# A change to a kernel

A Trainium2 kernel in Tile. Each change is traced through the code before it is run; then its result is given, and at the end why.

## The kernel

This version passes the check below. Parts that the changes do not touch are left out, as marked.

~~~python
from collections import deque
from contextlib import ExitStack, nullcontext
import concourse.bass as bass
import concourse.tile as tile
from concourse import mybir
from concourse.bass import ds
from concourse._compat import with_exitstack
F32 = mybir.dt.float32
F16 = mybir.dt.float16
BF16 = mybir.dt.bfloat16
I32 = mybir.dt.int32
U32 = mybir.dt.uint32
U16 = mybir.dt.uint16
AF = mybir.ActivationFunctionType
ALU = mybir.AluOpType
AX = mybir.AxisListType
PSUM = bass.MemoryType.PSUM
DRAM = bass.MemoryType.DRAM
D = 512
S = 512
E = 16
I = 192
WS = 64.0
IWS = 1.0 / WS
SPAN = 64.0
XW = 1024 + 4 * E
SGW = 2 * I + E
GRP = 8
FIRST = 2
RATE = 0.67
C_ID = 0
C_ESEG = C_ID + 128
C_J = C_ESEG + 16
C_LI = C_J + 16
C_SH = C_LI + 16
C_UT = C_SH + 16
C_TOT = C_UT + 128
P_BLK = 0
P_COL = P_BLK + 128
P_BQ = P_COL + 8
P_BK = P_BQ + 32
P_S1 = P_BK + 32
P_S2 = P_S1 + 128
P_TOT = P_S2 + 128
def geometry(nb):
    ntok = nb * S
    seg = ntok + 128
    ntile = (4 * ntok) // 128 + E - 1
    return ntok, seg, ntile
@with_exitstack
def body(ctx, tc, x, wqkv, memn, mw, rw, ebias, wgu, wdn, sgu, sdn, cst, pst, tio, out, dbg=None, nb=8):
    nc = tc.nc
    NTOK, SEG, NT = geometry(nb)
    NROW = E * SEG + 128
    con = ctx.enter_context(tc.tile_pool(name="con", bufs=1))
    dr = ctx.enter_context(tc.tile_pool(name="dr", bufs=1, space=DRAM))
    cs = con.tile([128, C_TOT], F32, name="cs")
    ident = cs[:, C_ID : C_ID + 128]
    mhalf = con.tile([128, 4], F32, name="mhalf")
    nc.vector.memset(mhalf, -0.5)
    half = con.tile([128, 2], F32, name="half")
    nc.vector.memset(half, 0.5)
    cmx = con.tile([128, 1], F32, name="cmx")
    nc.vector.memset(cmx, 0.0)
    xp_d = dr.tile([NTOK, D], F32, name="xp_d")
    q_d = dr.tile([nb, 4, 512, 512], F16, name="q_d")
    k_d = dr.tile([nb, 512, 512], F16, name="k_d")
    v_d = dr.tile([nb, 128, 4, 2, 128], F32, name="v_d")
    xs_d = dr.tile([NROW, XW], U16, name="xs_d")
    dn_d = dr.tile([E, 128, 1536], F16, name="dn_d")
    ld = ctx.enter_context(tc.tile_pool(name="ld", bufs=2))
    def load(b, qg, g):
        kt = ld.tile([128, 2, 512], F16, name="kt")
        nc.sync.dma_start(kt, k_d[b, g * 256 : (g + 1) * 256, :].rearrange("(j p) n -> p j n", p=128))
        qt = ld.tile([128, 2, 512], F16, name="qt")
        nc.sync.dma_start(qt, q_d[b, qg, g * 256 : (g + 1) * 256, :].rearrange("(j p) n -> p j n", p=128))
        vt = ld.tile([128, 4, 128], F32, name="vt")
        nc.sync.dma_start(vt, v_d[b, :, :, g, :])
        return kt, qt, vt
    def layernorm_stats(pool, src, n, tag):
        st = pool.tile([128, n, 6], F32, name=f"st{tag}")
        mv = pool.tile([128, n, 2], F32, name=f"mv{tag}")
        rs = pool.tile([128, n], F32, name=f"rs{tag}")
        for i in range(n):
            nc.vector.bn_stats(st[:, i, :], src[:, i, :])
            nc.vector.bn_aggr(mv[:, i, :], st[:, i, :])
        nc.gpsimd.tensor_scalar(rs, mv[:, :, 1], 1e-5, None, ALU.add)
        nc.gpsimd.tensor_tensor(rs, rs, mhalf[:, 0:n], ALU.pow)
        return mv, rs
    with ExitStack() as c0:
        w0 = c0.enter_context(tc.tile_pool(name="w0", bufs=1))
        a2 = c0.enter_context(tc.tile_pool(name="a2", bufs=2))
        a3 = c0.enter_context(tc.tile_pool(name="a3", bufs=3))
        pp = c0.enter_context(tc.tile_pool(name="pp", bufs=4, space=PSUM))
        pn = c0.enter_context(tc.tile_pool(name="pn", bufs=2, space=PSUM))
        pa = c0.enter_context(tc.tile_pool(name="pa", bufs=2, space=PSUM))
        x4s, xTs = {}, {}
        def load_x(b, n):
            x4s[b] = a3.tile([128, 4, 512], F32, name="x4", bufs=4)
            for t in range(0, 4, n):
                r0 = b * S + t * 128
                nc.sync.dma_start(
                    x4s[b][:, t : t + n, :], x[r0 : r0 + n * 128, :].rearrange("(t p) d -> p t d", p=128)
                )
        def normalize(b, t):
            if t == 0:
                xTs[b] = a2.tile([128, 8, 512], F16, name="xT")
            x4, xT = x4s[b], xTs[b]
            mv, rs = layernorm_stats(a3, x4[:, t : t + 1, :], 1, "0")
            xn = a2.tile([128, 512], F32, name="xn")
            row = a3.tile([128, 1024], F16, name="row")
            if b == 0:
                nc.vector.tensor_scalar(xn, x4[:, t, :], mv[:, 0, 0:1], rs[:, 0:1], ALU.subtract, ALU.mult)
            else:
                nc.vector.tensor_scalar(mv[:, 0, 0:1], mv[:, 0, 0:1], -1.0, None, ALU.mult)
                nc.gpsimd.tensor_scalar(xn, x4[:, t, :], mv[:, 0, 0:1], rs[:, 0:1], ALU.add, ALU.mult)
            nc.vector.tensor_copy(row[:, 0:512], xn)
            eng = nc.vector if (b, t) == (0, 3) else nc.gpsimd
            eng.tensor_tensor(row[:, 512:1024], xn, row[:, 0:512], ALU.subtract)
            nc.sync.dma_start_transpose(xT[:, :, t * 128 : (t + 1) * 128], row)
        load_x(0, 1)
        for t in range(4):
            normalize(0, t)
        wh = w0.tile([128, 4, 768], F16, name="wh")
        wl = w0.tile([128, 4, 768], F16, name="wl")
        for c in range(4):
            wf = a2.tile([128, 768], F32, name="wf")
            nc.scalar.dma_start(wf, wqkv[c * 128 : (c + 1) * 128, :])
            nc.scalar.activation(wh[:, c, :], wf, AF.Copy, scale=WS)
            nc.vector.scalar_tensor_tensor(wl[:, c, :], wf, WS, wh[:, c, :], ALU.mult, ALU.subtract)
        if nb > 1:
            load_x(1, 4)
        nc.sync.dma_start(cs, cst)
        pc = w0.tile([128, P_TOT], F32, name="pc")
        nc.sync.dma_start(pc, pst)
        ut16 = con.tile([128, 128], F16, name="ut16")
        nc.vector.tensor_copy(ut16, cs[:, C_UT : C_UT + 128])
        ones16 = con.tile([128, 128], F16, name="ones16")
        nc.vector.memset(ones16, 1.0)
        mwc = con.tile([128, 1], F32, name="mwc")
        nc.sync.dma_start(mwc, mw.partition_broadcast(128))
        wcol = con.tile([128, 1], F32, name="wcol")
# ... lines 143 to 145 left out
        vscale = con.tile([128, 1], F32, name="vscale")
        nc.vector.tensor_scalar(vscale, wcol, -IWS, IWS, ALU.mult, ALU.add)
        mm = w0.tile([128, 129], F32, name="mm")
        nc.sync.dma_start(mm, memn)
        nc.vector.tensor_scalar(mm[:, 0:128], mm[:, 0:128], wcol, None, ALU.mult)
        kst = [w0.tile([128, 512], F16, name=f"kst{i}") for i in range(2)]
        vst = [w0.tile([128, 4, 8, 32], F32, name=f"vst{i}") for i in range(2)]
        zero = w0.tile([128, 512], F16, name="zero")
        nc.vector.memset(zero, 0.0)
        for i in range(2):
            nc.vector.memset(vst[i], 0.0)
            nc.vector.memset(vst[i][:, :, :, 16:17], 1.0)
        qlp = []
        for g in range(4):
            q2 = w0.tile([128, 2, 512], F16, name=f"qlp{g}")
            nc.vector.tensor_scalar(q2[:, 1, :], zero, pc[:, P_COL + 4 + g : P_COL + 5 + g], None, ALU.add)
            qlp.append(q2)
        blk = w0.tile([128, 64], BF16, name="blk")
        nc.vector.tensor_copy(blk, pc[:, P_BQ : P_BQ + 64])
        def project(ps, xT, f0):
            terms = [(wh, c, k) for c in range(4) for k in (c, 4 + c)] + [(wl, c, c) for c in range(4)]
            for n, (w, c, k) in enumerate(terms):
                nc.tensor.matmul(ps, w[:, c, f0 : f0 + 128], xT[:, k, :], start=n == 0, stop=n == 11)
        def memory_part(b, g, sg):
            x4 = x4s[b]
            for th2 in range(2):
                am = pa.tile([128, 2, 129], F32, name="am")
                for t2 in range(2):
                    t = 2 * th2 + t2
                    nc.tensor.matmul(am[:, t2, :], sg[:, t * 128 : (t + 1) * 128], mm, start=True, stop=True)
                rd = a3.tile([128, 2], F32, name="rd")
                nc.vector.reciprocal(rd, am[:, :, 128])
                for t2 in range(2):
                    xc = x4[:, 2 * th2 + t2, g * 128 : (g + 1) * 128]
                    nc.vector.scalar_tensor_tensor(xc, am[:, t2, 0:128], rd[:, t2 : t2 + 1], xc, ALU.mult, ALU.add)
            if g == 3:
                nc.gpsimd.dma_start(xp_d[b * S : (b + 1) * S, :].rearrange("(t p) d -> p t d", p=128), x4)
        held, after = deque(), deque()
        for b in range(nb):
            x4, xT = x4s[b], xTs[b]
            kv = k_d[b].rearrange("(f t) n -> f t n", t=4)
            kp = pp.tile([128, 512], F32, name="pj")
            project(kp, xT, 512)
            kh = a2.tile([128, 512], F16, name="kh")
            kl = a2.tile([128, 512], F16, name="kl")
            kb = a2.tile([128, 1], F32, name="kb")
            nc.scalar.activation(kh, kp, AF.Copy, scale=IWS, accum_out=kb)
            nc.vector.tensor_scalar(kb, kb, kb, 1.0 / (S * S), ALU.mult, ALU.mult)
            nc.vector.scalar_tensor_tensor(kl, kp, IWS, kh, ALU.mult, ALU.subtract)
            sqk = a2.tile([128, 512], BF16, name="sqk")
# ... lines 196 to 199 left out
            for g in range(4):
                qp = pp.tile([128, 512], F32, name="pj")
                project(qp, xT, g * 128)
                if after:
                    after.popleft()()
                qh = a2.tile([128, 512], F16, name="qh")
                ql = qlp[g]
                nc.scalar.activation(qh, qp, AF.Copy, scale=IWS)
                nc.vector.scalar_tensor_tensor(ql[:, 0, :], qp, IWS, qh, ALU.mult, ALU.subtract)
                sq = a2.tile([128, 512], BF16, name="sq", bufs=5)
                nc.scalar.activation(sq, qp, AF.Square, scale=IWS)
                sqs.append(sq)
                if g == 0 and b + 2 < nb:
                    load_x(b + 2, 4)
                if b + 1 < nb:
                    normalize(b + 1, g)
                qv = q_d[b, g].rearrange("(f t) n -> f t n", t=4)
                nc.scalar.dma_start(qv[:, 0:2, :], qh.unsqueeze(1).to_broadcast([128, 2, 512]))
                nc.sync.dma_start(qv[:, 2:4, :], ql)
                ex = a2.tile([128, 512], F32, name="ex")
                th = a2.tile([128, 512], F32, name="th")
                sg = a3.tile([128, 512], F32, name="sg", bufs=4)
                nc.scalar.activation(ex, qp, AF.Exp, scale=IWS)
                nc.scalar.activation(th, qp, AF.Relu, scale=-IWS)
                nc.scalar.activation(sg, qp, AF.Relu, scale=IWS)
                nc.scalar.activation(th, th, AF.Tanh, scale=-0.5)
                nc.vector.scalar_tensor_tensor(ex, ex, 1.0, th, ALU.add, ALU.mult)
                nc.vector.scalar_tensor_tensor(ex, ex, 2.0, th, ALU.add, ALU.mult)
                nc.gpsimd.tensor_tensor(sg, sg, ex, ALU.add)
                held.append((b, g, sg))
                if len(held) > 2:
                    memory_part(*held.popleft())
            vs = vst[b % 2]
            vp = pp.tile([128, 4, 128], F32, name="pj")
            for t in range(4):
# ... lines 235 to 241 left out
            nc.scalar.activation(
                vs[:, :, :, 0:16], vp[:].rearrange("p t (h d) -> p t h d", h=8), AF.Copy, scale=vscale
            )
            nc.scalar.dma_start(v_d[b].rearrange("p t g n -> p (t g n)"), vs[:].rearrange("p t h d -> p (t h d)"))
            nrm = pn.tile([128, 512], F32, name="nrm")
            for g in range(4):
                lead = blk[:, 0:32]
                nc.tensor.matmul(nrm[32 * g : 32 * g + 32, :], lead, sqs[g], start=True, stop=g > 0)
            nc.tensor.matmul(nrm[0:32, :], blk[:, 32:64], sqk, start=False, stop=True)
            nx = a2.tile([128, 1], F32, name="nx")
            nc.vector.reduce_max(nx, nrm, AX.X)
            def bound(b=b, nx=nx, kb=kb, kv=kv):
                qk = pn.tile([128, 3], F32, name="nrm")
# ... lines 255 to 257 left out
                qc = a2.tile([128, 4], F32, name="qc")
                nc.vector.tensor_copy(qc[:, 2:3], qk[:, 0:1])
                nc.vector.tensor_scalar(qc[:, 0:2], qk[:, 1:3], qc[:, 2:3], None, ALU.mult)
                nc.gpsimd.tensor_tensor(qc[:, 0:2], qc[:, 0:2], half, ALU.pow)
                nc.vector.tensor_tensor(qc[:, 2:3], qc[:, 0:1], qc[:, 1:2], ALU.add)
                nc.vector.tensor_tensor(cmx, cmx, qc[:, 2:3], ALU.max)
# ... lines 264 to 266 left out
                kc = kst[b % 2]
                nc.gpsimd.tensor_scalar(kc, zero, qc[:, 3:4], None, ALU.add)
                nc.sync.dma_start(kv[:, 3, :], kc)
            after.append(bound)
        memory_part(*held.popleft())
        after.popleft()()
        while held:
            memory_part(*held.popleft())
        first = load(0, 0, 0)
        cp = pn.tile([1, 128], F32, name="nrm")
        nc.tensor.transpose(cp, cmx, ident)
        fl = con.tile([1, 2], F32, name="fl")
        fli = con.tile([1, 1], I32, name="fli")
# ... lines 280 to 283 left out
    with tc.If(tight < 1):
        with ExitStack() as cg:
            gp = cg.enter_context(tc.tile_pool(name="gp", bufs=2))
            gs = cg.enter_context(tc.tile_pool(name="gs", bufs=4, space=PSUM))
            gt = cg.enter_context(tc.tile_pool(name="gt", bufs=2, space=PSUM))
            for b in range(nb):
                kt = gp.tile([128, 4, 512], F16, name="gk")
                nc.sync.dma_start(kt, k_d[b].rearrange("(j p) n -> p j n", p=128))
                for g in range(4):
                    qt = gp.tile([128, 4, 512], F16, name="gq")
                    nc.sync.dma_start(qt, q_d[b, g].rearrange("(j p) n -> p j n", p=128))
                    mt = gt.tile([8, 512], F32, name="mt")
                    for t in range(4):
                        mx = gp.tile([128, 8], F32, name="mx")
                        for h in range(8):
                            j, r = h // 2, 64 * (h % 2)
                            sp = gs.tile([128, 512], F32, name="sp")
# ... lines 301 to 305 left out
                    m2 = gp.tile([8, 2, 512], F16, name="m2")
                    nc.vector.tensor_scalar(m2[:, 0, :], mt, -1.0 / 64.0, None, ALU.mult)
                    nc.vector.scalar_tensor_tensor(m2[:, 1, :], mt, -1.0 / 64.0, m2[:, 0, :], ALU.mult, ALU.subtract)
                    rows = q_d[b, g].rearrange("(h r) n -> h r n", r=64)
                    nc.sync.dma_start(rows[:, 19, :], m2[:, 0, :])
                    nc.sync.dma_start(rows[:, 23, :], m2[:, 1, :])
            nc.sync.dma_start(first[1], q_d[0, 0, 0:256, :].rearrange("(j p) n -> p j n", p=128))
    wp = ctx.enter_context(tc.tile_pool(name="wp", bufs=1))
    gu = wp.tile([128, E * 3072], F16, name="gu")
    sg_w = wp.tile([128, 4 * 2 * SGW], F16, name="sg_w")
    sd_w = wp.tile([128, 1536], F16, name="sd_w")
    eb = wp.tile([128, 16], F32, name="eb")
    msum = wp.tile([128, 16], F16, name="msum")
    nc.vector.memset(msum, 0.0)
    ids = wp.tile([128, NTOK // 128], I32, name="ids")
    nc.gpsimd.iota(ids, [[128, NTOK // 128]], base=0, channel_multiplier=1)
    fidx = wp.tile([128, 1], I32, name="fidx")
    nc.gpsimd.iota(fidx, [[0, 1]], base=NTOK, channel_multiplier=1)
    tis = wp.tile([16, NT], F32, name="tis")
    done = wp.tile([16, 1], F32, name="done")
    nc.vector.memset(done, 0.0)
    li16 = wp.tile([16, 16], F16, name="li16")
    nc.vector.tensor_copy(li16, cs[0:16, C_LI : C_LI + 16])
    one16 = wp.tile([16, 1], F32, name="one16")
    nc.vector.memset(one16, 1.0)
    sm = ctx.enter_context(tc.tile_pool(name="sm", bufs=2))
    tf = ctx.enter_context(tc.tile_pool(name="tf", bufs=4))
    rt = ctx.enter_context(tc.tile_pool(name="rt", bufs=3))
    fill_d = dr.tile([128, XW], U16, name="fill_d")
    def behind(ins):
        return nullcontext() if ins is None else tc.issue_after(ins.ins)
    def free_of(ins, others, why):
        for o in others:
            tc.declare_no_dep(ins.ins, o.ins, reason=why)
    row_writes, row_reads, out_adds, out_writes = [], [], [], []
    ROWS = "other rows of the sorted buffer"
    OUTS = "other rows of the output"
    def ffn_up(ps, xt, wt, w, reg=None):
        n = 0
        for c in range(4):
            for xk, wo in ((c, 0), (c, 1), (4 + c, 0)):
                o = (2 * c + wo) * w
                rhs = wt[:, o : o + w] if reg is None else wt[:, ds(reg + o, w)]
                m = nc.tensor.matmul(ps, xt[:, xk, :], rhs, start=n == 0, stop=n == 11)
                n += 1
        return m
    def ffn_turn(pst, h):
        pt = pst.tile([128, 256], F32, name="m")
        nc.tensor.transpose(pt[:, 0:128], h[:, 0:128], ident)
        nc.tensor.transpose(pt[:, 128:256], h[:, 128:256], ident)
        hh = sm.tile([128, 256], F16, name="hh")
        hl = sm.tile([128, 256], F16, name="hl")
        nc.scalar.activation(hh, pt, AF.Copy)
        nc.vector.tensor_tensor(hl, pt, hh, ALU.subtract)
        return hh, hl
    def ffn_down(psy, hh, hl, wt):
        py = psy.tile([128, 512], F32, name="m")
# ... lines 363 to 370 left out
        ):
            nc.tensor.matmul(py, l, wt[0:r, o : o + 512], start=i == 0, stop=i == 4)
        return py
    def glu(ps, table):
        h = sm.tile([128, 256], F32, name="h")
        if table:
            nc.scalar.activation(h[:, 0:192], ps[:, 0:192], AF.Silu, scale=IWS)
            nc.vector.scalar_tensor_tensor(h[:, 0:192], ps[:, 192:384], IWS, h[:, 0:192], ALU.mult, ALU.mult)
        else:
            nc.scalar.activation(h[:, 0:192], ps[:, 0:192], AF.Tanh, scale=0.5 * IWS)
            nc.vector.scalar_tensor_tensor(h[:, 0:192], h[:, 0:192], 1.0, ps[:, 0:192], ALU.add, ALU.mult)
            nc.vector.scalar_tensor_tensor(h[:, 0:192], ps[:, 192:384], 0.5 * IWS * IWS, h[:, 0:192], ALU.mult, ALU.mult)
        nc.vector.tensor_copy(h[:, 192:256], h[:, 128:192])
        return h
    class List:
        def __init__(self, n, final):
            self.n, self.final, self.regs = n, final, {}
        def count(self, psm):
            ct = psm.tile([16, 1], F32, name="m")
            nc.tensor.matmul(ct, msum, ones16[:, 0:1], start=True, stop=True)
            ci = sm.tile([16, 1], I32, name="ci", bufs=1)
            nc.vector.tensor_scalar(ci, ct, 127.0 if self.final else 0.0, None, ALU.add)
            nc.vector.tensor_scalar(ci, ci, 7, None, ALU.arith_shift_right)
            self.av = av = sm.tile([16, 1], F32, name="av", bufs=1)
            nc.vector.tensor_tensor(av, ci, done, ALU.subtract)
            self.av16 = sm.tile([16, 1], F16, name="av16", bufs=1)
            nc.vector.tensor_copy(self.av16, av)
        def ends(self, psm):
            av, n = self.av, self.n
            cu = psm.tile([16, 2], F32, name="m")
            nc.tensor.matmul(cu[:, 0:1], li16, self.av16, start=True, stop=True)
            nc.tensor.matmul(cu[:, 1:2], cs[0:16, C_SH : C_SH + 16], done, start=True, stop=True)
            cus = sm.tile([16, 2], F32, name="cus", bufs=1)
            nc.vector.tensor_copy(cus, cu)
            self.af = sm.tile([16, n], F32, name="af", bufs=1)
            nc.vector.tensor_scalar(self.af, tis[:, 0:n], cus[:, 0:1], None, ALU.is_ge)
            self.bc = sm.tile([16, 1], F32, name="bc", bufs=1)
            nc.vector.tensor_tensor(self.bc, cus[:, 1:2], av, ALU.subtract)
            nc.vector.tensor_scalar(self.bc, self.bc, 128.0, float(SEG), ALU.mult, ALU.add)
            self.cus = cus
        def rows(self, psm):
            av, n = self.av, self.n
            er = psm.tile([1, 2, n], F32, name="m")
            nc.tensor.matmul(er[:, 0, :], one16, self.af, start=True, stop=True)
            nc.tensor.matmul(er[:, 1, :], self.bc, self.af, start=True, stop=True)
            self.ei = sm.tile([1, n], I32, name="ei")
            nc.vector.tensor_scalar(self.ei, er[:, 0, :], float(E - 1), None, ALU.min)
            d0 = sm.tile([1, 1], F32, name="d0", bufs=1)
            nc.vector.tensor_scalar(d0, done[0:1, :], 128.0, None, ALU.mult)
            bf = sm.tile([1, n], F32, name="bf", bufs=1)
            nc.vector.scalar_tensor_tensor(bf, tis[0:1, 0:n], 128.0, er[:, 1, :], ALU.mult, ALU.add)
            self.bi = sm.tile([1, n], I32, name="bi")
            nc.vector.tensor_scalar(self.bi, bf, d0, float(E * SEG), ALU.add, ALU.min)
            if not self.final:
                dt = sm.tile([16, 1], F32, name="dt", bufs=1)
                nc.vector.tensor_tensor(dt, av, self.cus[:, 0:1], ALU.subtract)
                nc.vector.tensor_scalar(dt, dt, float(n), 0.0, ALU.add, ALU.max)
                nc.vector.tensor_tensor(dt, dt, av, ALU.min)
                nc.vector.tensor_tensor(done, done, dt, ALU.add)
        def values(self, what, engine, t, top):
            g = t // GRP
            key = (what, engine, g)
            if key not in self.regs:
                src = self.ei if what == "e" else self.bi
                with behind(last.get(engine)):
                    _, v = nc.values_load_multi_w_load_instructions(
# ... lines 437 to 442 left out
                self.regs[key] = v
            return self.regs[key][t - g * GRP]
    last = {}
    queue = deque()
    pipe = {"cur": None}
    SP, ACT, PE = mybir.EngineType.SP, mybir.EngineType.Activation, mybir.EngineType.PE
    class Page:
        def __init__(self, lst, t, nw, no):
            self.lst, self.t, self.nw, self.no, self.stage = lst, t, nw, no, 0
        def load(self, stage):
            if stage >= 1 and self.stage < 1:
                base = self.lst.values("b", SP, self.t, E * SEG)
                ev = self.lst.values("e", SP, self.t, E - 1)
                self.xr = rt.tile([128, 8, 128], F16, name="xr")
                i1 = nc.sync.dma_start_transpose(self.xr.bitcast(U16), xs_d[ds(base, 128), 0:1024])
                self.mt = rt.tile([128, 4], U16, name="mt", bufs=8)
                i2 = nc.sync.dma_start(self.mt, xs_d[ds(base, 128), ds(ev * 4 + 1024, 4)])
                last[SP] = i2
                for i in (i1, i2):
                    free_of(i, row_writes[self.nw :], ROWS)
                    row_reads.append(i)
                self.stage = 1
            if stage >= 2 and self.stage < 2:
                ea = self.lst.values("e", ACT, self.t, E - 1)
                self.wt = rt.tile([128, 1536], F16, name="dw")
                last[ACT] = nc.scalar.dma_start(self.wt, dn_d[ds(ea, 1)].rearrange("o p n -> (o p) n"))
                self.stage = 2
        def up(self, psm, table):
            ep = self.lst.values("e", PE, self.t, E - 1)
            ps = psm.tile([128, 384], F32, name="m")
            last[PE] = ffn_up(ps, self.xr, gu, 384, ep * 3072)
            self.h = glu(ps, table)
        def store(self, py):
            y = tf.tile([128, 512], F32, name="f32t")
            nc.vector.tensor_scalar(y, py, self.mt[:, 0:2].bitcast(F32), None, ALU.mult)
            i = nc.gpsimd.indirect_dma_start(
                out,
                bass.IndirectOffsetOnAxis(ap=self.mt[:, 2:4].bitcast(U32), axis=0),
# ... lines 481 to 485 left out
            )
            free_of(i, out_writes[self.no :], OUTS)
            out_adds.append(i)
    def advance(u, psu, pst, psy, table):
        if u is not None:
            u.load(2)
        c = pipe["cur"]
        if c is not None:
            hh, hl = ffn_turn(pst, c.h)
        if u is not None:
            u.up(psu, table)
        if c is not None:
            c.store(ffn_down(psy, hh, hl, c.wt))
        for d, nxt in enumerate(list(queue)[0:2]):
            nxt.load(2 - d)
        pipe["cur"] = u
    cuts = {b: 16 * (b + 1) - 15 for b in range(FIRST, nb - 1)}
    cuts = {b: n - cuts.get(b - 1, 0) for b, n in cuts.items()}
    n_last = NT - sum(cuts.values())
    with ExitStack() as c1:
        at = c1.enter_context(tc.tile_pool(name="at", bufs=2))
        pb = c1.enter_context(tc.tile_pool(name="pb", bufs=3))
        x1p = c1.enter_context(tc.tile_pool(name="x1p", bufs=4))
        ps_s = c1.enter_context(tc.tile_pool(name="ps_s", bufs=2, space=PSUM))
        ps_v = c1.enter_context(tc.tile_pool(name="ps_v", bufs=1, space=PSUM))
        ps_m = c1.enter_context(tc.tile_pool(name="ps_m", bufs=3, space=PSUM))
        wst = c1.enter_context(tc.tile_pool(name="wst", bufs=1))
        wloads, wjobs, wlate = deque(), deque(), deque()
        def stage(parts, n):
            box = []
            def fetch():
                t = wst.tile([128, 768], F32, name="stg", bufs=3)
                for p0, src in parts:
                    if len(src.shape) == 3:
                        d = t[:, 0 : n * src.shape[1]].rearrange("p (c n) -> p c n", n=n)
                        nc.sync.dma_start(d, src)
                    else:
                        nc.sync.dma_start(t[p0 : p0 + src.shape[0], 0:n], src)
                box.append(t)
            wloads.append(fetch)
            return box
        def split(box, o, n, hi, lo, p0=0, then=None):
            def job():
                src = box[0][:, o : o + n]
                nc.gpsimd.tensor_scalar(hi(), src, WS, 0.0, ALU.mult, ALU.add)
                def rest():
                    h = lo() if p0 else hi()
                    nc.vector.scalar_tensor_tensor(lo(), src[p0:128, :], WS, h, ALU.mult, ALU.subtract)
                    if then is not None:
                        then()
                return rest
            wjobs.append((job, o == 0))
        def add_up(src, dst, w, n0, n):
            per = min(4, 768 // n)
            for c0 in range(0, 4, per):
                box = stage([(0, src[c0 * 128 : (c0 + per) * 128, :].rearrange("(c p) n -> p c n", p=128))], n)
                for c in range(c0, c0 + per):
                    o = 2 * c * w + n0
                    hi, lo = dst[:, o : o + n], dst[:, o + w : o + w + n]
                    split(box, (c - c0) * n, n, lambda hi=hi: hi, lambda lo=lo: lo)
        def add_down(src, keep, then):
            w = []
            def tile():
                if not w:
                    w.append(keep if keep is not None else wst.tile([128, 1536], F16, name="w16"))
                return w[0]
            box = stage([(0, src[0:128, :])], 512)
            split(box, 0, 512, lambda: tile()[:, 0:512], lambda: tile()[:, 512:1024])
            box = stage([(0, src[128:192, :]), (64, src[128:192, :])], 512)
            split(
                box, 0, 512, lambda: tile()[:, 1024:1536], lambda: tile()[64:128, 1024:1536], 64, lambda: then(tile())
            )
        add_up(rw, sg_w, SGW, 384, E)
        add_up(sgu, sg_w, SGW, 0, 384)
        add_down(sdn, sd_w, lambda w: None)
        for e in range(E):
            add_up(wgu[e], gu[:, e * 3072 : e * 3072 + 3072], 384, 0, 384)
            add_down(wdn[e], None, lambda w, e=e: nc.sync.dma_start(dn_d[e], w))
        def weights(n):
            while wlate:
                wlate.popleft()()
            for _ in range(n):
                if wjobs:
                    job, first = wjobs.popleft()
                    if first and wloads:
                        wloads.popleft()()
                    wlate.append(job())
        def small_loads():
            nc.sync.dma_start(eb, ebias.partition_broadcast(128))
            nc.sync.dma_start(tis, tio.partition_broadcast(16))
            fill = at.tile([128, 4, XW], U16, name="rows", bufs=1)[:, 0, :]
            nc.vector.memset(fill, 0)
            nc.vector.tensor_copy(
                fill[:, 1024:XW].bitcast(I32).rearrange("p (e k) -> p e k", k=2)[:, :, 1], fidx.to_broadcast([128, E])
            )
            nc.sync.dma_start(fill_d, fill)
            nc.sync.dma_start(xs_d[E * SEG : E * SEG + 128, :], fill)
            nc.sync.dma_start(out[NTOK : NTOK + 128, :], fill[:, 0:1024].bitcast(F32))
        def scores(kt, qt, kc):
            pt = []
            for j in range(2):
                sp = ps_s.tile([128, 2, 512], F32, name="sp")
                for i in range(2):
                    r = slice(64 * i, 64 * i + 64)
                    nc.tensor.matmul(sp[:, i, :], kt[r, j, kc * 128 : (kc + 1) * 128], qt[r, j, :], start=True, stop=True)
                p = pb.tile([128, 2, 512], F32, name="p")
                nc.scalar.activation(p, sp, AF.Exp, scale=0.25)
                pt.append(p)
            return pt
        def values(pv, vt, kc, pt):
            for h in range(4):
                nc.tensor.matmul(
                    pv[32 * h : 32 * h + 32, :],
                    vt[:, kc, 32 * h : 32 * h + 32],
                    pt[h // 2][:, h % 2, :],
                    start=kc == 0,
                    stop=kc == 3,
                )
        def gather_heads(pv, qg, g, x1):
            pe = tf.tile([128, 512], F32, name="f32t")
            nc.vector.tensor_copy(pe, pv)
            def rest():
                ptr = ps_m.tile([128, 4, 4, 32], F32, name="m")
                for t in range(4):
                    nc.tensor.transpose(ptr[:, t].rearrange("p h d -> p (h d)"), pe[:, t * 128 : (t + 1) * 128], ident)
                rc = sm.tile([128, 4, 4], F32, name="rc")
                nc.vector.reciprocal(rc, ptr[:, :, :, 16])
                ad = sm.tile([128, 4, 4, 16], F32, name="ad", bufs=1)
                nc.vector.tensor_tensor(ad, ptr[:, :, :, 0:16], rc.unsqueeze(3).to_broadcast([128, 4, 4, 16]), ALU.mult)
                f0 = qg * 128 + g * 64
                for u in range(2):
                    xc = x1[u][:, :, f0 : f0 + 64]
                    nc.vector.tensor_tensor(xc, xc, ad[:, 2 * u : 2 * u + 2].rearrange("p t h d -> p t (h d)"), ALU.add)
            return rest
        soon = deque()
        nothing = lambda: None
        def after_batch(b, x1):
            xts = []
            rows = at.tile([128, 4, XW], U16, name="rows", bufs=1)
            s = sm.tile([128, 4, 16], F32, name="s", bufs=1)
            def norm_rows(t):
                xs = x1[t // 2]
                mv, rs = layernorm_stats(sm, xs[:, t % 2 : t % 2 + 1, :], 1, "1")
                xn = tf.tile([128, 512], F32, name="f32t")
                nc.vector.tensor_scalar(xn, xs[:, t % 2, :], mv[:, 0, 0:1], rs[:, 0:1], ALU.subtract, ALU.mult)
                rowf = rows[:, t, 0:1024].bitcast(F16)
                nc.vector.tensor_copy(rowf[:, 0:512], xn)
                nc.vector.tensor_tensor(rowf[:, 512:1024], xn, rowf[:, 0:512], ALU.subtract)
            def turn(t):
                xt = at.tile([128, 8, 128], F16, name="xt", bufs=3)
                nc.sync.dma_start_transpose(xt, rows[:, t, 0:1024].bitcast(F16))
                xts.append(xt)
            class Shared:
                def __init__(self, t):
                    self.t, self.wt = t, sd_w
                def load(self, stage):
                    pass
                def up(self, psm, table):
                    ps = psm.tile([128, SGW], F32, name="m")
                    ffn_up(ps, xts[self.t], sg_w, SGW)
                    self.h = glu(ps, table)
                    nc.scalar.activation(s[:, self.t, :], ps[:, 384:400], AF.Tanh, scale=0.5 * IWS)
                def store(self, py):
                    t = self.t
                    y = tf.tile([128, 512], F32, name="f32t")
                    nc.vector.scalar_tensor_tensor(y, py, IWS, x1[t // 2][:, t % 2, :], ALU.mult, ALU.add)
                    r0 = b * S + t * 128
                    i = nc.sync.dma_start(out[r0 : r0 + 128, :], y)
                    free_of(i, out_adds, OUTS)
                    out_writes.append(i)
            def shared(t):
                pace["credit"] -= 1.0
                advance(Shared(t), ps_m, ps_m, ps_m, False)
            for t in range(4):
                soon.append(lambda t=t: norm_rows(t))
            for t in range(3):
                soon.append(lambda t=t: turn(t))
            soon.append(nothing)
            soon.append(lambda: shared(0))
            soon.append(lambda: turn(3))
            for t in range(1, 4):
                soon.append(lambda t=t: shared(t))
            soon.extend(router(b, rows, s))
            if b in cuts:
                lst = List(cuts[b], False)
                soon.append(lambda: lst.count(ps_m))
                soon.append(lambda: lst.ends(ps_m))
                soon.append(lambda: lst.rows(ps_m))
                soon.append(nothing)
                soon.append(
                    lambda: queue.extend(Page(lst, t, len(row_writes), 4 * (b + 1)) for t in range(cuts[b]))
                )
        def router(b, rows, s):
            f4 = [128, 4, 4, 16]
            sb = sm.tile([128, 4, 16], F32, name="sb", bufs=1)
            m8 = sm.tile([128, 4, 8], F32, name="m8", bufs=1)
            i8 = sm.tile([128, 4, 8], U32, name="i8", bufs=1)
            oh = sm.tile(f4, F32, name="oh", bufs=1)
            mk = sm.tile([128, 4, 16], F16, name="mk", bufs=1)
            def choose():
                nc.vector.tensor_scalar(s, s, 0.5, 0.5, ALU.mult, ALU.add)
                nc.vector.tensor_tensor(sb, s, eb.unsqueeze(1).to_broadcast([128, 4, 16]), ALU.add)
                for t in range(4):
                    nc.vector.max(m8[:, t, :], sb[:, t, :])
                    nc.vector.max_index(i8[:, t, :], m8[:, t, :], sb[:, t, :])
                nc.vector.tensor_copy(m8[:, :, 0:4], i8[:, :, 0:4])
                jx = cs[:, C_J : C_J + 16].unsqueeze(1).unsqueeze(1).to_broadcast(f4)
                nc.vector.tensor_tensor(oh, m8[:, :, 0:4].unsqueeze(3).to_broadcast(f4), jx, ALU.is_equal)
                with nc.allow_low_precision("sums of zeros and a one"):
                    nc.vector.reduce_sum(mk, oh.rearrange("p t k e -> p t e k"), AX.X)
            def weigh():
                pos = ps_m.tile([128, 4, 16], F32, name="m")
                for t in range(4):
                    nc.tensor.matmul(pos[:, t, :], ones16, msum, start=True, stop=False)
                    for u in range(t):
                        nc.tensor.matmul(pos[:, t, :], ones16, mk[:, u, :], start=False, stop=False)
                    nc.tensor.matmul(pos[:, t, :], ut16, mk[:, t, :], start=False, stop=True)
                nc.vector.tensor_tensor(s, s, mk, ALU.mult)
                ws = sm.tile([128, 4], F32, name="ws")
                nc.vector.reduce_sum(ws, s, AX.X)
                nc.vector.tensor_scalar(ws, ws, 1e-20, None, ALU.add)
                nc.vector.reciprocal(ws, ws)
                nc.vector.tensor_scalar(ws, ws, IWS, None, ALU.mult)
                meta = rows[:, :, 1024:XW].bitcast(F32).rearrange("p t (e k) -> p t e k", k=2)
                nc.vector.tensor_tensor(meta[:, :, :, 0], s, ws.unsqueeze(2).to_broadcast([128, 4, 16]), ALU.mult)
                nc.vector.tensor_copy(
                    meta.bitcast(I32)[:, :, :, 1], ids[:, 4 * b : 4 * b + 4].unsqueeze(2).to_broadcast([128, 4, 16])
                )
                sl = sm.tile([128, 4, 16], F32, name="sl", bufs=1)
                eseg = cs[:, C_ESEG : C_ESEG + 16].unsqueeze(1).to_broadcast([128, 4, 16])
                nc.vector.tensor_tensor(sl, pos, eseg, ALU.add)
                nc.vector.tensor_tensor(oh, oh, sl.unsqueeze(2).to_broadcast(f4), ALU.mult)
                slf = sm.tile([128, 4, 4], F32, name="slf", bufs=1)
                nc.vector.reduce_sum(slf, oh, AX.X)
                sli = sm.tile([128, 4, 4], I32, name="sli", bufs=1)
                nc.vector.tensor_copy(sli, slf)
                for t in range(4):
                    nc.vector.tensor_tensor(msum, msum, mk[:, t, :], ALU.add)
                    for k in range(4):
                        i = nc.gpsimd.indirect_dma_start(
                            xs_d,
                            bass.IndirectOffsetOnAxis(ap=sli[:, t, k : k + 1].bitcast(U32), axis=0),
                            rows[:, t, :],
                            None,
                            bounds_check=NROW - 1,
                            oob_is_err=True,
                        )
                        free_of(i, row_writes, ROWS)
                        free_of(i, row_reads, ROWS)
                        row_writes.append(i)
            return [choose, nothing, weigh]
        groups = [(b, qg, g) for b in range(nb) for qg in range(4) for g in range(2)]
        ops = {0: first}
        x1s = {}
        prev = rest = None
        def finish(prev):
            i, kc, pv, pt = prev
            b, qg, g = groups[i]
            values(pv, ops[i][2], kc, pt)
            if kc == 3:
                del ops[i]
                rest = gather_heads(pv, qg, g, x1s[b])
                if (qg, g) == (3, 1):
                    x1 = x1s.pop(b)
                    return lambda: (rest(), after_batch(b, x1))
                return rest
            return None
        pace = {"credit": 0.0}
        rate = [0.0 if b <= FIRST else RATE for b in range(nb)]
        n_jobs = len(wjobs)
        pairs = -(-n_jobs // (32 * min(nb, FIRST + 1) - 6))
        for i, (b, qg, g) in enumerate(groups):
            if (qg, g) == (0, 0):
                x1s[b] = [x1p.tile([128, 2, 512], F32, name="x1") for _ in range(2)]
# ... lines 760 to 762 left out
            for kc in range(4):
                if kc == 0:
                    pv = ps_v.tile([128, 512], F32, name="pv")
                if kc == 1 and i + 1 < len(groups):
                    ops[i + 1] = load(*groups[i + 1])
                cur = (i, kc, pv, scores(ops[i][0], ops[i][1], kc))
# ... lines 769 to 776 left out
                if i == 0 and kc > 0:
                    wloads.popleft()()
                if i > 0:
                    weights(pairs)
                if soon:
                    soon.popleft()()
                pace["credit"] = min(pace["credit"] + rate[b], 2.0)
                if pace["credit"] >= 1.0 and queue:
                    advance(queue.popleft(), ps_m, ps_m, ps_m, False)
                    pace["credit"] -= 1.0
        finish(prev)()
        while wjobs or wlate:
            weights(1)
        while soon:
            soon.popleft()()
            if queue:
                advance(queue.popleft(), ps_m, ps_m, ps_m, False)
        final = List(n_last, True)
        final.count(ps_m)
        if queue:
            advance(queue.popleft(), ps_m, ps_m, ps_m, False)
        cn = ps_m.tile([1, 16], F32, name="m")
        nc.tensor.matmul(cn, ones16[:, 0:1], msum, start=True, stop=True)
        cni = wp.tile([1, 16], I32, name="cni")
        nc.vector.tensor_copy(cni, cn)
        final.ends(ps_m)
        if queue:
            advance(queue.popleft(), ps_m, ps_m, ps_m, False)
        final.rows(ps_m)
        prev = None
        for e0 in range(0, E, 8):
            with behind(prev):
# ... lines 809 to 815 left out
            for e in range(8):
                prev = nc.sync.dma_start(xs_d[ds(v[e] + (e0 + e) * SEG, 128), :], fill_d)
                free_of(prev, row_writes, ROWS)
                free_of(prev, row_reads, ROWS)
                row_writes.append(prev)
    with ExitStack() as c2:
        ps_u = c2.enter_context(tc.tile_pool(name="ps_u", bufs=3, space=PSUM))
        ps_t = c2.enter_context(tc.tile_pool(name="ps_t", bufs=2, space=PSUM))
        ps_y = c2.enter_context(tc.tile_pool(name="ps_y", bufs=3, space=PSUM))
        queue.extend(Page(final, t, len(row_writes), 4 * nb) for t in range(n_last))
        while queue:
            advance(queue.popleft(), ps_u, ps_t, ps_y, True)
        advance(None, ps_u, ps_t, ps_y, True)
def constants(seg):
    import numpy as np
# ... lines 831 to 850 left out
    q[:, P_S2 : P_S2 + 128] = r == 8 + h
    return c, q
def arrays_of(inputs):
    import numpy as np
    g = {k.split("_", 2)[2]: np.asarray(v) for k, v in inputs.items()}
    nb = g["x"].shape[0]
    ntok, seg, ntile = geometry(nb)
    c, q = constants(seg)
    a = {
# ... lines 860 to 872 left out
    }
    return {k: np.ascontiguousarray(v) for k, v in a.items()}, nb
def kernel(**inputs):
    import numpy as np
    import concourse.bacc as bacc
    from concourse.bass_utils import run_bass_kernel_spmd
    arrays, nb = arrays_of(inputs)
    ntok = nb * S
    nc = bacc.Bacc("TRN2", target_bir_lowering=False, num_devices=1)
    args = [
        nc.dram_tensor(f"in_{k}", a.shape, mybir.dt.from_np(a.dtype), kind="ExternalInput").ap()
        for k, a in arrays.items()
    ]
    o = nc.dram_tensor("out_0", (ntok + 128, D), F32, kind="ExternalOutput").ap()
    with tile.TileContext(nc) as tc:
        body(tc, *args, o, nb=nb)
    r = run_bass_kernel_spmd(nc, [{f"in_{k}": a for k, a in arrays.items()}], core_ids=[0])
    return np.asarray(r.results[0]["out_0"])[:ntok].reshape(nb, S, D)
~~~

## The check

Each version is built for the chip and then run in the instruction-level simulator with its race detector on. The run must end, and the outputs must be finite and agree with the reference within bounds. A version can fail by a data race, a semaphore race, a deadlock, NaN or inf, wrong values, a read of memory that it has not written, or a refusal by the build. The simulator fills memory that was never written with NaN and refuses most reads of bytes that still belong to an earlier tile. Tile gives a tile its slot at its first write; tiles of one tag take their slots in the order in which the code first writes them, while other ready work may be reordered; a deadlock over slots is found when the kernel is built. The race detector takes semaphore waits and drains, with what follows from them, as order. Queue order serves between TensorE's matmuls and transposes, except in the row-tile case below; on another engine it does not order a compute instruction's write after an earlier compute instruction's read, whatever the distance. It also counts as data races, when nothing orders them, two engines on one PSUM bank and 32-partition quadrant, reads included; two matmuls from different row tiles of one tiling mode into one bank and quadrant; and two Pool instructions in which different Q7 cores both read or both write the same 16 partitions, the cores being counted from each operand's start partition. A wait on an engine's compute instruction covers its earlier compute instructions. Most reads of SBUF or PSUM bytes last written under another tensor's name are refused, padding included.

## Change 1, to the kernel above

~~~diff
--- before.py
+++ after.py
@@ -26,8 +26,8 @@
 XW = 1024 + 4 * E
 SGW = 2 * I + E
 GRP = 8
-FIRST = 2
-RATE = 0.67
+FIRST = 1
+RATE = 0.4
 C_ID = 0
 C_ESEG = C_ID + 128
 C_J = C_ESEG + 16
@@ -114,7 +114,10 @@
             else:
                 nc.vector.tensor_scalar(mv[:, 0, 0:1], mv[:, 0, 0:1], -1.0, None, ALU.mult)
                 nc.gpsimd.tensor_scalar(xn, x4[:, t, :], mv[:, 0, 0:1], rs[:, 0:1], ALU.add, ALU.mult)
-            nc.vector.tensor_copy(row[:, 0:512], xn)
+            if b == 0:
+                nc.scalar.activation(row[:, 0:512], xn, AF.Copy)
+            else:
+                nc.vector.tensor_copy(row[:, 0:512], xn)
             eng = nc.vector if (b, t) == (0, 3) else nc.gpsimd
             eng.tensor_tensor(row[:, 512:1024], xn, row[:, 0:512], ALU.subtract)
             nc.sync.dma_start_transpose(xT[:, :, t * 128 : (t + 1) * 128], row)
@@ -124,12 +127,10 @@
         wh = w0.tile([128, 4, 768], F16, name="wh")
         wl = w0.tile([128, 4, 768], F16, name="wl")
         for c in range(4):
-            wf = a2.tile([128, 768], F32, name="wf")
+            wf = a2.tile([128, 768], F32, name="wf", bufs=4)
             nc.scalar.dma_start(wf, wqkv[c * 128 : (c + 1) * 128, :])
             nc.scalar.activation(wh[:, c, :], wf, AF.Copy, scale=WS)
             nc.vector.scalar_tensor_tensor(wl[:, c, :], wf, WS, wh[:, c, :], ALU.mult, ALU.subtract)
-        if nb > 1:
-            load_x(1, 4)
         nc.sync.dma_start(cs, cst)
         pc = w0.tile([128, P_TOT], F32, name="pc")
         nc.sync.dma_start(pc, pst)
@@ -153,8 +154,8 @@
         zero = w0.tile([128, 512], F16, name="zero")
         nc.vector.memset(zero, 0.0)
         for i in range(2):
-            nc.vector.memset(vst[i], 0.0)
-            nc.vector.memset(vst[i][:, :, :, 16:17], 1.0)
+            nc.gpsimd.memset(vst[i], 0.0)
+            nc.gpsimd.memset(vst[i][:, :, :, 16:17], 1.0)
         qlp = []
         for g in range(4):
             q2 = w0.tile([128, 2, 512], F16, name=f"qlp{g}")
@@ -180,6 +181,8 @@
                     nc.vector.scalar_tensor_tensor(xc, am[:, t2, 0:128], rd[:, t2 : t2 + 1], xc, ALU.mult, ALU.add)
             if g == 3:
                 nc.gpsimd.dma_start(xp_d[b * S : (b + 1) * S, :].rearrange("(t p) d -> p t d", p=128), x4)
+        if nb > 1:
+            load_x(1, 4)
         held, after = deque(), deque()
         for b in range(nb):
             x4, xT = x4s[b], xTs[b]
@@ -218,7 +221,7 @@
                 nc.sync.dma_start(qv[:, 2:4, :], ql)
                 ex = a2.tile([128, 512], F32, name="ex")
                 th = a2.tile([128, 512], F32, name="th")
-                sg = a3.tile([128, 512], F32, name="sg", bufs=4)
+                sg = a3.tile([128, 512], F32, name="sg", bufs=5)
                 nc.scalar.activation(ex, qp, AF.Exp, scale=IWS)
                 nc.scalar.activation(th, qp, AF.Relu, scale=-IWS)
                 nc.scalar.activation(sg, qp, AF.Relu, scale=IWS)
@@ -227,7 +230,7 @@
                 nc.vector.scalar_tensor_tensor(ex, ex, 2.0, th, ALU.add, ALU.mult)
                 nc.gpsimd.tensor_tensor(sg, sg, ex, ALU.add)
                 held.append((b, g, sg))
-                if len(held) > 2:
+                if len(held) > 3:
                     memory_part(*held.popleft())
             vs = vst[b % 2]
             vp = pp.tile([128, 4, 128], F32, name="pj")
@@ -656,6 +659,7 @@
             def shared(t):
                 pace["credit"] -= 1.0
                 advance(Shared(t), ps_m, ps_m, ps_m, False)
+            route = router(b, rows, s)
             for t in range(4):
                 soon.append(lambda t=t: norm_rows(t))
             for t in range(3):
@@ -665,16 +669,37 @@
             soon.append(lambda: turn(3))
             for t in range(1, 4):
                 soon.append(lambda t=t: shared(t))
-            soon.extend(router(b, rows, s))
+            soon.extend([route[0], nothing, route[1]])
             if b in cuts:
                 lst = List(cuts[b], False)
                 soon.append(lambda: lst.count(ps_m))
                 soon.append(lambda: lst.ends(ps_m))
                 soon.append(lambda: lst.rows(ps_m))
-                soon.append(nothing)
-                soon.append(
-                    lambda: queue.extend(Page(lst, t, len(row_writes), 4 * (b + 1)) for t in range(cuts[b]))
-                )
+                soon.extend([nothing] * 8)
+                soon.append(lambda: queue.extend(pages(lst, 4 * (b + 1))))
+            if b == nb - 1:
+                soon.clear()
+                for t in range(4):
+                    norm_rows(t)
+                    if t % 2 == 1:
+                        fill(1)
+                for t in range(3):
+                    turn(t)
+                fill(1)
+                shared(0)
+                turn(3)
+                for t in range(1, 4):
+                    shared(t)
+                fill(1)
+                route[0]()
+                fill(1)
+                route[1]()
+        def pages(lst, no):
+            return [Page(lst, t, len(row_writes), no) for t in range(lst.n)]
+        def fill(n):
+            for _ in range(n):
+                if queue:
+                    advance(queue.popleft(), ps_m, ps_m, ps_m, False)
         def router(b, rows, s):
             f4 = [128, 4, 4, 16]
             sb = sm.tile([128, 4, 16], F32, name="sb", bufs=1)
@@ -733,7 +758,7 @@
                         free_of(i, row_writes, ROWS)
                         free_of(i, row_reads, ROWS)
                         row_writes.append(i)
-            return [choose, nothing, weigh]
+            return choose, weigh
         groups = [(b, qg, g) for b in range(nb) for qg in range(4) for g in range(2)]
         ops = {0: first}
         x1s = {}
@@ -784,25 +809,19 @@
                 if pace["credit"] >= 1.0 and queue:
                     advance(queue.popleft(), ps_m, ps_m, ps_m, False)
                     pace["credit"] -= 1.0
+        while soon:
+            soon.popleft()()
         finish(prev)()
         while wjobs or wlate:
             weights(1)
-        while soon:
-            soon.popleft()()
-            if queue:
-                advance(queue.popleft(), ps_m, ps_m, ps_m, False)
         final = List(n_last, True)
-        final.count(ps_m)
-        if queue:
-            advance(queue.popleft(), ps_m, ps_m, ps_m, False)
         cn = ps_m.tile([1, 16], F32, name="m")
         nc.tensor.matmul(cn, ones16[:, 0:1], msum, start=True, stop=True)
         cni = wp.tile([1, 16], I32, name="cni")
         nc.vector.tensor_copy(cni, cn)
-        final.ends(ps_m)
-        if queue:
-            advance(queue.popleft(), ps_m, ps_m, ps_m, False)
-        final.rows(ps_m)
+        for part in (final.count, final.ends, final.rows):
+            part(ps_m)
+            fill(1)
         prev = None
         for e0 in range(0, E, 8):
             with behind(prev):
@@ -822,7 +841,7 @@
         ps_u = c2.enter_context(tc.tile_pool(name="ps_u", bufs=3, space=PSUM))
         ps_t = c2.enter_context(tc.tile_pool(name="ps_t", bufs=2, space=PSUM))
         ps_y = c2.enter_context(tc.tile_pool(name="ps_y", bufs=3, space=PSUM))
-        queue.extend(Page(final, t, len(row_writes), 4 * nb) for t in range(n_last))
+        queue.extend(pages(final, 4 * nb))
         while queue:
             advance(queue.popleft(), ps_u, ps_t, ps_y, True)
         advance(None, ps_u, ps_t, ps_y, True)
~~~

### Trace

1. Hunks in order.
- `FIRST = 1`, `RATE = 0.4`: alter `rate` and `cuts`.
- `normalize`: for b == 0 the fp16 copy into `row` moves from Vector to Scalar.
- `wf` gets `bufs=4` in `a2`.
- `load_x(1, 4)` moves below the definition of `memory_part`.
- `vst` memsets move to Pool.
- `sg` gets `bufs=5`; `held` goes to depth 3.
- `after_batch`: `route` is taken early, eight `nothing` entries precede the queue extension, and the last batch runs its parts directly with `fill(1)`.
- `pages` and `fill` are new; `router` returns a pair.
- The tail drains `soon` before `finish(prev)()`, moves `cn`, and interleaves `fill(1)` with the final list.
- c2 uses `pages(final, 4 * nb)`.

2. Scalar copy in `normalize`. `nc.scalar.activation(row[:, 0:512], xn, AF.Copy)` reads SBUF fp32 and writes SBUF fp16, which is legal. `xn` is written by Vector just before. The subtraction reads the same bytes afterwards under the same name, and Tile supplies the waits.

3. `wf` at four slots: 768 × 4 = 3072 bytes a slot, two slots more, so 6144 bytes. `sg` adds 2048 bytes. The growth is 8 KiB in the c0 phase. The big `w0` items are `wh` and `wl` at 6 KiB each, `vst` 4 KiB × 2, `pc` about 1.8 KiB, and `qlp` 2 KiB × 4. `a2` is about 16 KiB for `xT`, 12 for `wf` and about 30 for the rest. `a3` holds 32 for `x4`, 10 for `sg` and 6 for `row`. That is well under the roughly 208 KiB per partition that the Trainium skill's SBUF page gives.

4. `held` depth 3: does `x4s[b]` survive? `x4` has 4 slots. After g = 3 of batch b, three entries are held. They are drained at g = 0, 1, 2 of batch b+1 plus the one explicit pop after the batch loop body. The explicit call sequence `memory_part(*held.popleft())`, `after.popleft()()`, `while held` stands after the loop and drains all three at the end. `x4` of batch b+2 is loaded at g = 0 of batch b, so batches b-1, b, b+1 and b+2 are live at most: four slots. At most four `sg` are live when the newest is made, against five slots. No wait turns back here.

5. `load_x(1, 4)` moved: `normalize(1, 0)` runs in the loop at b = 0, g = 0, after it. `x4s[1]` exists. The Pool memsets of `vst` are ordered against the second memset and the Scalar write by Tile. Both Pool memsets start at partition 0, so each core keeps its own partitions.

6. Weight jobs. `rw` gives 4, `sgu` 4, `sdn` 2, and each expert 4 + 2 = 6, so 106 jobs. `pairs` = ceil(106 / (64 - 6)) = 2; 53 calls from slot 4 end at slot 56, inside batch 1's 64 slots. The pages of the first list come later, so `gu` and `dn_d` are written first.

7. Names. `fill` and `pages` are defined in the c1 block before `after_batch` is called. The tile called `fill` in `small_loads` is local. `lst.n` equals `cuts[b]`. `soon.clear()` for b = 7 follows a drained `soon`, so it only removes its own closures. `cn` reads `msum` after `route[1]()` updated it.

8. Lists, with the default nb = 8. The raw cuts are 17, 33, 49, 65, 81, 97, so the differences are 17, 16, 16, 16, 16, 16, sum 97. NT = 128 + 15 = 143, so `n_last` = 46. `er` needs 2 × 46 × 4 = 368 bytes, which fits one bank.

9. Does the page queue keep up? Each batch has 32 slots at 0.4 = 12.8 credits, less 4 for `shared`, so 8.8 pages a batch while a list adds 16. The old rate gave 21.4 - 4 = 17.4. The new backlog therefore grows. `soon` for a cut batch has 28 entries, so list 1's pages arrive near the end of batch 2 with the credit capped at 2.0: about 2 pops there. By the end of batch 7: about 2 + 5 × 8.8 = 46 pops.

10. What does a late page still read? `values` takes `src = self.ei if what == "e" else self.bi`, and loads registers once per engine per group of GRP = 8. `Page.up` asks for `("e", PE, g)` when the page itself runs. Thus a list's `ei` is read until its last group starts on PE. `self.ei = sm.tile([1, n], I32, name="ei")` and `bi` have no own `bufs`, so they have the two slots of `sm`.

11. Middle trip. List 5's `rows` is traced in batch 6 near slot 21 and needs list 3's `ei` slot. List 3 covers pops 34 to 49, with its last group at its page 8, the 42nd pop. Pops traced by then: 2 + 3 × 8.8 + about 4.4 = 33. The slot is freed only by readers traced later. Could a reordering scheduler still get through? The `er` tile holds one of three "m" banks while its reader waits; two banks may still carry pages 34 to 42. This point alone need not close a cycle.

12. Last trip. `final.rows` writes the seventh `ei`, so it needs list 5's slot. List 5 is pages 65 to 80 counting from 0, and its second group starts on PE at page 73, the 74th pop. Before `final.rows` there are about 46 pops, five `fill(1)` in the last batch, and two from the `for part in` loop: about 53. The remaining readers of list 5's `ei` lie in c2.

13. Does c2 depend on `final.rows`? c1 holds ps_s 2 × 2 banks, ps_v 1, ps_m 3: all 8 banks. c2 asks for 3 + 2 + 3 = 8 banks, so its tiles need the `ps_m` banks back. `er` of the final list is read by the write of `ei` and by `bf`, so its bank stays held until `ei` has a slot. That slot waits for page 73's register load, issued behind earlier c2 matmuls (`behind(last.get(engine))`), which cycle through the c2 banks. The cycle closes: final `ei` → list 5's last reader → c2 PSUM tiles → `er` bank → final `ei`.

14. Unseen lines: 437 to 442 of `values` and 769 to 776 of the loop are left out. The printed `src = self.ei` and the per-group key suffice. The number of batches comes from inputs not shown; the default is 8, and with very few batches the backlog would not matter.

15. Weighing. The memory growth, the Scalar copy, the deeper `held` and the new closures look sound. The lowered rate with two-slot `ei` and `bi` tiles leaves readers of an old list behind the first write of a list two later. The forecast is a slot deadlock found at build; a stale read is the lesser alternative.

Verdict before the run: it deadlocks (chance of passing: 14 in 100).

### Result

The version deadlocked.

~~~text
DeadlockException: Deadlock detected!
Tile dw_17364 (needed by I-17365, InstDMACopy from kernel.py::471) is waiting for a slot of tag 'dw' (without tag= or offset=, a tile's tag is its name) of pool 'rt' (bufs=3); all of that tag's slots are held by dw_17112, dw_17165, dw_17272.
Tile hh_17373 (needed by I-17375, InstActivation from kernel.py::361) is waiting for a slot of tag 'hh' (without tag= or offset=, a tile's tag is its name) of pool 'sm' (bufs=2); all of that tag's slots are held by hh_17240, hh_17315.
Tile ei_17121 (needed by I-17122, InstTensorScalarPtr from kernel.py::420) is waiting for a slot of tag 'ei' (without tag= or offset=, a tile's tag is its name) of pool 'sm' (bufs=2); all of that tag's slots are held by ei_14575, ei_15979.
Tile mt_17549 (needed by I-17550, InstDMACopy from kernel.py::462) is waiting for a slot of tag 'mt' (without tag= or offset=, a tile's tag is its name) of pool 'rt' (bufs=8); all of that tag's slots are held by mt_17064, mt_17116, mt_17169, mt_17310, mt_17368, mt_17426, mt_17467, mt_17508.
Tile m_17469 (needed by I-17470, InstMatmult from kernel.py::357) is waiting for a slot of tag 'm' (without tag= or offset=, a tile's tag is its name) of pool 'ps_t' (bufs=2); all of that tag's slots are held by m_17370, m_17428.
Tile h_17530 (needed by I-17531, InstActivation from kernel.py::380) is waiting for a slot of tag 'h' (without tag= or offset=, a tile's tag is its name) of pool 'sm' (bufs=2); all of that tag's slots are held by h_17448, h_17489.
Tile m_17640 (needed by I-17641, InstMatmult from kernel.py::352) is waiting for a slot of tag 'm' (without tag= or offset=, a tile's tag is its name) of pool 'ps_u' (bufs=3); all of that tag's slots are held by m_17517, m_17558, m_17599.
If the tiles on a line above must be live at the same time, raise bufs= for their tag or give some of them another tag.
  line 906, in kernel: with tile.TileContext(nc) as tc:
~~~

## Why change 1 failed

Another version passed the same check. Against the failing version:

~~~diff
--- before.py
+++ after.py
@@ -27,7 +27,7 @@
 SGW = 2 * I + E
 GRP = 8
 FIRST = 1
-RATE = 0.4
+RATE = 0.53
 C_ID = 0
 C_ESEG = C_ID + 128
 C_J = C_ESEG + 16
@@ -416,13 +416,13 @@
             er = psm.tile([1, 2, n], F32, name="m")
             nc.tensor.matmul(er[:, 0, :], one16, self.af, start=True, stop=True)
             nc.tensor.matmul(er[:, 1, :], self.bc, self.af, start=True, stop=True)
-            self.ei = sm.tile([1, n], I32, name="ei")
+            self.ei = sm.tile([1, n], I32, name="eif" if self.final else "ei", bufs=1 if self.final else 5)
             nc.vector.tensor_scalar(self.ei, er[:, 0, :], float(E - 1), None, ALU.min)
             d0 = sm.tile([1, 1], F32, name="d0", bufs=1)
             nc.vector.tensor_scalar(d0, done[0:1, :], 128.0, None, ALU.mult)
             bf = sm.tile([1, n], F32, name="bf", bufs=1)
             nc.vector.scalar_tensor_tensor(bf, tis[0:1, 0:n], 128.0, er[:, 1, :], ALU.mult, ALU.add)
-            self.bi = sm.tile([1, n], I32, name="bi")
+            self.bi = sm.tile([1, n], I32, name="bif" if self.final else "bi", bufs=1 if self.final else 5)
             nc.vector.tensor_scalar(self.bi, bf, d0, float(E * SEG), ALU.add, ALU.min)
             if not self.final:
                 dt = sm.tile([16, 1], F32, name="dt", bufs=1)
~~~

Cause: a tag with too few slots for the backlog. `self.ei = sm.tile([1, n], I32, name="ei")` takes the two slots of `sm`, and `values` still reads it when a page of that list runs.

With the default nb = 8 there are six lists of 17, 16, 16, 16, 16, 16 pages, then the final one. `RATE = 0.4` gives 12.8 - 4 = 8.8 pages a batch against 16 added. About 53 pops precede `final.rows`. The final `ei` needs the slot of batch 5's list, whose second PE load belongs to the 74th pop, traced in c2.

The message shows `ei_17121` waiting on `ei_14575` and `ei_15979`, likely those of batches 5 and 6. Likely the unfinished `er` keeps a `ps_m` bank that `ps_y` needs; then `hh`, `dw`, `h`, `mt`, `ps_t` and `ps_u` back up.

In the kernel before the change, 17.4 × 4 is about 70 pops, plus 16 in the final drain and two more, past 74.

The names `eif` and `bif` remove the final list's wait, and five slots make only batch 6's list wait, for batch 1's: a cure. `RATE = 0.53` shrinks the backlog. Each hunk alone: not run. The deciding rule is slots given at first write, as the check says, and reused after the tile's last use, here a read; the message shows the slots still held.

On a chip. The build stops while the instructions are being ordered, so no program exists and nothing reaches a chip.

The trace in hindsight. Step 12 decided it: about 53 pops against the 74th holds on a recount, and the message names `ei`.

Step 13, "c2 PSUM tiles → `er` bank", is too wide. `ps_u` and `ps_t` tiles hold slots in the message, so likely only `ps_y` lacks a bank; the message does not print that link.

Step 6, "batch 1's 64 slots", is false: a batch has 32, and 64 is batches 0 and 1 together. Slot 56 still lies in batch 1.

Step 3, "about 30 for the rest": the printed `a2` tiles give about 25 KiB, other lines being left out.

Step 14 left the batch count open; the deadlock agrees with eight without printing it. The doubt of step 11 is answered if the two holders are batches 5 and 6: list 5's `ei` then got its slot, so the middle wait was passed.

Step 4's "plus the one explicit pop" is wrong for a batch b that has a successor: g = 0, 1, 2 of batch b+1 drain all three entries, and the explicit pop stands after the whole loop and serves the last batch only. The slot count is unaffected.

To carry over. When a change slows the consumers of a queue, count for each tile the queued items still read how many later tiles of its tag are first written before its last reader is traced. Compare that with `bufs`, the last producer before a pool change included.
